# Pool, Scalar and Vector step schedule of the recurrent scan: ring refill split over steps, Pool side work placed between the two decays, chunk norm and gate slots shifted

A Trainium2 kernel in raw Bass, reviewed for correctness before it was run.

## The reference

~~~python
import numpy as np
import jax
import jax.numpy as jnp
def _softmax(x, axis=-1):
    return jax.nn.softmax(x, axis=axis)
def _gelu(x):
    return jax.nn.gelu(x, approximate=True)
def _silu(x):
    return jax.nn.silu(x)
def _sigmoid(x):
    return jax.nn.sigmoid(x)
def _layernorm(x, axis=-1, eps=1e-05):
    m = jnp.mean(x, axis=axis, keepdims=True)
    v = jnp.var(x, axis=axis, keepdims=True)
    return (x - m) / jnp.sqrt(v + eps)
def _scatter_add(tgt, idx, src, axis=0):
    return tgt.at[idx].add(src)
def _segment_sum(src, seg, n):
    return jax.ops.segment_sum(src, seg, n)
kernel_name = 'mk_sandwich_d1_jaxref_r8_02f88b'
def setup_inputs(seed: int=0):
    np.random.seed(seed)
    _w = jnp.asarray
    def _L0_attn_setup():
        import jax, jax.numpy as jnp
        import numpy as np
        DIM = 128
        D_INNER = 128
        N_STATE = 32
        N_BLOCKS = 4
        TOP_K = 2
        ROUTER_TEMP = 1.0
        INIT_BETA_BIAS = 2.0
        BATCH = 16
        T = 256
        def _xavier(key, shape):
            fan_out, fan_in = shape
            lim = jnp.sqrt(6.0 / (fan_in + fan_out))
            return jax.random.uniform(key, shape, jnp.float32, -lim, lim)
        def _cell_scan(x_rnn, W_router, W_kv, W_beta, b_beta, W_q):
            Tt, batch, D = x_rnn.shape
            n, nb = (N_STATE, N_BLOCKS)
            xf = x_rnn.reshape(Tt * batch, D)
            logits = (xf @ W_router.T).reshape(Tt, batch, nb) / ROUTER_TEMP
            kv = (xf @ W_kv.T).reshape(Tt, batch, nb, 2, n)
            beta = jax.nn.sigmoid((xf @ W_beta.T).reshape(Tt, batch, nb, n) + b_beta)
            q = (xf @ W_q.T).reshape(Tt, batch, n)
            S0 = jnp.zeros((batch, nb, n, n), x_rnn.dtype)
            rows = jnp.arange(batch)[:, None]
            def step(S, inp):
                logits_t, k_t, v_t, beta_t, q_t = inp
                _, idx = jax.lax.top_k(logits_t, TOP_K)
                mask = jnp.zeros_like(logits_t).at[rows, idx].set(1.0)
                sm = jax.nn.softmax(logits_t, axis=-1)
                uw = mask * sm
                uw = uw / (uw.sum(-1, keepdims=True) + 1e-08)
                kn = k_t / (jnp.linalg.norm(k_t, axis=-1, keepdims=True) + 1e-06)
                retrieved = jnp.einsum('bnij,bnj->bni', S, kn)
                delta = v_t - retrieved
                outer = delta[..., :, None] * kn[..., None, :]
                S_upd = jnp.tanh(beta_t[..., None] * S + outer)
                w = uw[..., None, None]
                S_new = (1.0 - w) * S + w * S_upd
                Sq = jnp.einsum('bnij,bj->bni', S_new, q_t)
                block_out = Sq * (Sq * jax.nn.sigmoid(Sq))
                out_t = jnp.einsum('bn,bnd->bd', sm, block_out)
                return (S_new, out_t)
            S_final, outs = jax.lax.scan(step, S0, (logits, kv[..., 0, :], kv[..., 1, :], beta, q))
            return (outs, S_final)
        def _reference_tuple_inner(x, W_in, W_router, W_kv, W_beta, b_beta, W_q, W_out):
            x_proj = jax.nn.silu(x @ W_in.T)
            x_rnn = jnp.transpose(x_proj, (1, 0, 2))
            cell_out, S_final = _cell_scan(x_rnn, W_router, W_kv, W_beta, b_beta, W_q)
            y = jnp.transpose(cell_out, (1, 0, 2)) @ W_out.T
            return (y, S_final)
        key = jax.random.key(seed)
        ks = jax.random.split(key, 7)
        x = jax.random.normal(ks[0], (BATCH, T, DIM), jnp.float32)
        W_in = _xavier(ks[1], (D_INNER, DIM))
        W_router = _xavier(ks[2], (N_BLOCKS, D_INNER))
        W_kv = _xavier(ks[3], (N_BLOCKS * 2 * N_STATE, D_INNER))
        W_beta = _xavier(ks[4], (N_BLOCKS * N_STATE, D_INNER))
        b_beta = jnp.full((N_BLOCKS, N_STATE), INIT_BETA_BIAS, jnp.float32)
        W_q = _xavier(ks[5], (N_STATE, D_INNER))
        W_out = _xavier(ks[6], (DIM, N_STATE))
        return {'x': x, 'W_in': W_in, 'W_router': W_router, 'W_kv': W_kv, 'W_beta': W_beta, 'b_beta': b_beta, 'W_q': W_q, 'W_out': W_out}
    _L0_attn_in = _L0_attn_setup()
    def _L0_ffn_setup():
        import jax, jax.numpy as jnp
        import numpy as np
        D_IN, D_HID = (128, 512)
        def _ternary(key, shape):
            return jax.random.randint(key, shape, -1, 2).astype(jnp.float32)
        def _tlin(x, w, s):
            return jnp.einsum('bsi,oi->bso', x, w) * s
        key = jax.random.key(seed)
        ks = jax.random.split(key, 12)
        inv = lambda fan: 1.0 / np.sqrt(fan).astype(np.float32)
        return {'x': jax.random.normal(ks[0], (4, 256, D_IN), dtype=jnp.float32), 'w1_w': _ternary(ks[1], (D_HID, D_IN)), 'w1_s': jax.random.uniform(ks[2], (D_HID,), dtype=jnp.float32) * inv(D_IN), 'w2_w': _ternary(ks[3], (D_HID, D_IN)), 'w2_s': jax.random.uniform(ks[4], (D_HID,), dtype=jnp.float32) * inv(D_IN), 'h1_w': _ternary(ks[5], (D_HID, D_HID)), 'h1_s': jax.random.uniform(ks[6], (D_HID,), dtype=jnp.float32) * inv(D_HID), 'h2_w': _ternary(ks[7], (D_HID, D_HID)), 'h2_s': jax.random.uniform(ks[8], (D_HID,), dtype=jnp.float32) * inv(D_HID), 'w3_w': _ternary(ks[9], (D_IN, D_HID)), 'w3_s': jax.random.uniform(ks[10], (D_IN,), dtype=jnp.float32) * inv(D_HID)}
    _L0_ffn_in = _L0_ffn_setup()
    _d = {'L0_attn_x': _L0_attn_in['x'], 'L0_attn_W_in': _L0_attn_in['W_in'], 'L0_attn_W_router': _L0_attn_in['W_router'], 'L0_attn_W_kv': _L0_attn_in['W_kv'], 'L0_attn_W_beta': _L0_attn_in['W_beta'], 'L0_attn_b_beta': _L0_attn_in['b_beta'], 'L0_attn_W_q': _L0_attn_in['W_q'], 'L0_attn_W_out': _L0_attn_in['W_out'], 'L0_ffn_w1_w': _L0_ffn_in['w1_w'], 'L0_ffn_w1_s': _L0_ffn_in['w1_s'], 'L0_ffn_w2_w': _L0_ffn_in['w2_w'], 'L0_ffn_w2_s': _L0_ffn_in['w2_s'], 'L0_ffn_h1_w': _L0_ffn_in['h1_w'], 'L0_ffn_h1_s': _L0_ffn_in['h1_s'], 'L0_ffn_h2_w': _L0_ffn_in['h2_w'], 'L0_ffn_h2_s': _L0_ffn_in['h2_s'], 'L0_ffn_w3_w': _L0_ffn_in['w3_w'], 'L0_ffn_w3_s': _L0_ffn_in['w3_s']}
    _x0 = _d['L0_attn_x']
    _d['L0_attn_x'] = jax.random.normal(jax.random.fold_in(jax.random.key(seed), 1), (8, 512, 128), dtype=_x0.dtype)
    del _x0
    return _d
def reference(L0_attn_x, L0_attn_W_in, L0_attn_W_router, L0_attn_W_kv, L0_attn_W_beta, L0_attn_b_beta, L0_attn_W_q, L0_attn_W_out, L0_ffn_w1_w, L0_ffn_w1_s, L0_ffn_w2_w, L0_ffn_w2_s, L0_ffn_h1_w, L0_ffn_h1_s, L0_ffn_h2_w, L0_ffn_h2_s, L0_ffn_w3_w, L0_ffn_w3_s):
    def _L0_attn_ref(x, W_in, W_router, W_kv, W_beta, b_beta, W_q, W_out):
        import jax, jax.numpy as jnp
        import numpy as np
        DIM = 128
        D_INNER = 128
        N_STATE = 32
        N_BLOCKS = 4
        TOP_K = 2
        ROUTER_TEMP = 1.0
        INIT_BETA_BIAS = 2.0
        BATCH = 16
        T = 256
        def _xavier(key, shape):
            fan_out, fan_in = shape
            lim = jnp.sqrt(6.0 / (fan_in + fan_out))
            return jax.random.uniform(key, shape, jnp.float32, -lim, lim)
        def _cell_scan(x_rnn, W_router, W_kv, W_beta, b_beta, W_q):
            Tt, batch, D = x_rnn.shape
            n, nb = (N_STATE, N_BLOCKS)
            xf = x_rnn.reshape(Tt * batch, D)
            logits = (xf @ W_router.T).reshape(Tt, batch, nb) / ROUTER_TEMP
            kv = (xf @ W_kv.T).reshape(Tt, batch, nb, 2, n)
            beta = jax.nn.sigmoid((xf @ W_beta.T).reshape(Tt, batch, nb, n) + b_beta)
            q = (xf @ W_q.T).reshape(Tt, batch, n)
            S0 = jnp.zeros((batch, nb, n, n), x_rnn.dtype)
            rows = jnp.arange(batch)[:, None]
            def step(S, inp):
                logits_t, k_t, v_t, beta_t, q_t = inp
                _, idx = jax.lax.top_k(logits_t, TOP_K)
                mask = jnp.zeros_like(logits_t).at[rows, idx].set(1.0)
                sm = jax.nn.softmax(logits_t, axis=-1)
                uw = mask * sm
                uw = uw / (uw.sum(-1, keepdims=True) + 1e-08)
                kn = k_t / (jnp.linalg.norm(k_t, axis=-1, keepdims=True) + 1e-06)
                retrieved = jnp.einsum('bnij,bnj->bni', S, kn)
                delta = v_t - retrieved
                outer = delta[..., :, None] * kn[..., None, :]
                S_upd = jnp.tanh(beta_t[..., None] * S + outer)
                w = uw[..., None, None]
                S_new = (1.0 - w) * S + w * S_upd
                Sq = jnp.einsum('bnij,bj->bni', S_new, q_t)
                block_out = Sq * (Sq * jax.nn.sigmoid(Sq))
                out_t = jnp.einsum('bn,bnd->bd', sm, block_out)
                return (S_new, out_t)
            S_final, outs = jax.lax.scan(step, S0, (logits, kv[..., 0, :], kv[..., 1, :], beta, q))
            return (outs, S_final)
        def _reference_tuple_inner(x, W_in, W_router, W_kv, W_beta, b_beta, W_q, W_out):
            x_proj = jax.nn.silu(x @ W_in.T)
            x_rnn = jnp.transpose(x_proj, (1, 0, 2))
            cell_out, S_final = _cell_scan(x_rnn, W_router, W_kv, W_beta, b_beta, W_q)
            y = jnp.transpose(cell_out, (1, 0, 2)) @ W_out.T
            return (y, S_final)
        return _reference_tuple_inner(x, W_in, W_router, W_kv, W_beta, b_beta, W_q, W_out)[0]
    def _L0_ffn_ref(x, w1_w, w1_s, w2_w, w2_s, h1_w, h1_s, h2_w, h2_s, w3_w, w3_s):
        import jax, jax.numpy as jnp
        import numpy as np
        D_IN, D_HID = (128, 512)
        def _ternary(key, shape):
            return jax.random.randint(key, shape, -1, 2).astype(jnp.float32)
        def _tlin(x, w, s):
            return jnp.einsum('bsi,oi->bso', x, w) * s
        h = jax.nn.silu(_tlin(x, w1_w, w1_s)) * _tlin(x, w2_w, w2_s)
        h = jax.nn.gelu(_tlin(h, h1_w, h1_s), approximate=False)
        h = jax.nn.gelu(_tlin(h, h2_w, h2_s), approximate=False)
        return _tlin(h, w3_w, w3_s)
    x = L0_attn_x
    x = x + _layernorm(_L0_attn_ref(_layernorm(x, axis=-1), L0_attn_W_in, L0_attn_W_router, L0_attn_W_kv, L0_attn_W_beta, L0_attn_b_beta, L0_attn_W_q, L0_attn_W_out), axis=-1)
    x = x + _layernorm(_L0_ffn_ref(_layernorm(x, axis=-1), L0_ffn_w1_w, L0_ffn_w1_s, L0_ffn_w2_w, L0_ffn_w2_s, L0_ffn_h1_w, L0_ffn_h1_s, L0_ffn_h2_w, L0_ffn_h2_s, L0_ffn_w3_w, L0_ffn_w3_s), axis=-1)
    return x
_drawn_inputs = setup_inputs
def setup_inputs(seed=0):
    import zlib
    import numpy as np
    out = dict(_drawn_inputs(seed))
    spreads = {'L0_attn_b_beta': (2.0, 0.2)}
    factors = {}
    for name, (base, spread) in spreads.items():
        noise = np.random.default_rng([zlib.crc32(name.encode()), seed]).standard_normal(out[name].shape)
        drawn = base * np.exp(spread * noise) if base else spread * noise
        out[name] = jnp.asarray(drawn.astype(out[name].dtype))
    for name, factor in factors.items():
        out[name] = (out[name] * factor).astype(out[name].dtype)
    return out
~~~

## The kernel before

This version passed the check below.

Parts that the change does not touch are left out, as marked.

~~~python
import concourse.bass as bass
from concourse import mybir
from contextlib import ExitStack
F32 = mybir.dt.float32
ALU = mybir.AluOpType
ACT = mybir.ActivationFunctionType
AX = mybir.AxisListType
def some(count):
    return not isinstance(count, int) or count > 0
class Count:
    def __init__(self, eng, sem, per_turn, base=0):
        self.eng, self.sem, self.per_turn, self.base, self.n = eng, sem, per_turn, base, 0
    def inc(self, ins):
        self.n += 1
        ins.then_inc(self.sem, 1)
    def wait(self, turn):
        self.eng.wait_ge(self.sem, turn * self.per_turn + (self.base + self.n))
    def close(self):
        assert self.n == self.per_turn, (self.n, self.per_turn)
def sandwich(nc, x, W_inT, W_kqrT, W_vT, W_betaT, b_beta, W_out_rows, w1T, w2T, h1T, h2T, w3T,
             w1_s, w2_s, h1_s, h2_s, w3_s, ident_in, own_seq_in, out):
    B, T, D = x.shape
    P = 128
    NB = 4
    N = 32
    IG = P // (B * NB)
    NI = N // IG
    HI = NI // 2
    TQ = T // P
    KQ = NB * N + N + NB
    CH = 32
    GR = CH // 2
    NC = T // CH
    BH = B // 4
    SR = 4
    HID = w1T.shape[1]
    MH = HID // P
    EPS = 1e-5
    with ExitStack() as ctx:
        def sb(name, shape):
            return ctx.enter_context(nc.sbuf_tensor(name, shape, F32))
        def sem(name):
            return ctx.enter_context(nc.semaphore(name))
        kn_d = nc.dram_tensor("kn_scratch", (B, NB, T, N), F32, kind="Internal").ap()
        q_d = nc.dram_tensor("q_scratch", (B, T, N), F32, kind="Internal").ap()
# ... lines 46 to 66 left out
        minus_half = sb("minus_half", [P, 16])
        v_all = sb("v_all", [P, NI, T + GR])
        beta_all = sb("beta_all", [P, NI, T + GR])
        r_all = sb("r_all", [P, 3, T + GR])
        w_out = sb("w_out", [P, NI, D])
        own_seq = sb("own_seq", [P, B])
        REG = 30600
# ... lines 74 to 86 left out
        QB = TQ * B
# ... lines 88 to 121 left out
        q_ring = carve(CH, N)
        beta_ring = carve(NI, CH)
        w_ring = carve(2, CH)
        S = carve(SR, NI, N)
        Pk = carve(CH, NI, N + 1)
        delta = carve(NI)
        outer = carve(NI, N)
        bS = carve(NI, N)
        pre = carve(NI, N)
        U = carve(NI, N)
        G = carve(NI, N)
# ... lines 133 to 138 left out
        TK = B * CH
# ... lines 140 to 159 left out
        PS = ctx.enter_context(nc.psum_tensor("PS", [P, 8, 512], F32))
# ... lines 161 to 198 left out
        padded = sem("padded")
        ring_in = [sem(f"ring_in{h}") for h in range(2)]
        filled = [sem(f"filled{h}") for h in range(2)]
        state0 = sem("state0")
        blended = [sem(f"blended{h}") for h in range(2)]
        Pk_ready = [sem(f"Pk_ready{h}") for h in range(2)]
        delta_ready = [sem(f"delta_ready{h}") for h in range(2)]
        outer_ready = [sem(f"outer_ready{h}") for h in range(2)]
        bS_ready = [sem(f"bS_ready{h}") for h in range(2)]
        pre_ready = [sem(f"pre_ready{h}") for h in range(2)]
        U_ready = [sem(f"U_ready{h}") for h in range(2)]
        G_ready = [sem(f"G_ready{h}") for h in range(2)]
        q_used = sem("q_used")
        sq_psum = [sem(f"sq_psum{h}") for h in range(2)]
        sq_a_ready = [sem(f"sq_a_ready{h}") for h in range(2)]
        sq_b_ready = [sem(f"sq_b_ready{h}") for h in range(2)]
# ... lines 215 to 243 left out
        PROJ_WEIGHTS = 16 * 6
        FFN_WEIGHTS = 16 * 12
        PAIRS = B // 2
        block = ctx.enter_context(nc.Block())
        @block.sync
        def _(sync):
            def load_x(b, p):
                sync.dma_start(x_in[:, p], x[bass.ds(b, 1)].rearrange("o (q p) d -> p (o q) d", p=P)
                               ).then_inc(x_loaded[p], 16)
            def spread(b, p):
                own = bass.ds(b * NB * IG, NB * IG)
                sync.wait_ge(v_staged, b + 1)
                sync.dma_start(v_all[own, :, 0:T], v_st[:, p]).then_inc(v_stored[p], 16)
                sync.wait_ge(beta_staged, b + 1)
                sync.dma_start(beta_all[own, :, 0:T], beta_st[:, p]).then_inc(beta_stored[p], 16)
            load_x(0, 0)
            for dst, src in ((ident[:, :], ident_in), (w_in[:, :], W_inT)):
# ... lines 261 to 281 left out
            def store_kq(q):
# ... lines 283 to 286 left out
                sync.dma_start(q_d[:, q * P:(q + 1) * P, :].rearrange("b p j -> p b j"),
                               kq_st[:, tiles, NB * N:NB * N + N]).then_inc(kq_stored, 16)
            def load_ring(t0, half):
                slots = slice(half * GR, (half + 1) * GR)
                sync.dma_start(kn_ring[:, slots].rearrange("p t j -> p (t j)"),
                               kn_d[:, :, bass.ds(t0, GR), :].rearrange("b n t j -> (b n) (t j)")
                               .unsqueeze(1).to_broadcast([B * NB, IG, GR * N])).then_inc(ring_in[half], 16)
                sync.dma_start(q_ring[:, slots].rearrange("p t j -> p (t j)"),
                               q_d[:, bass.ds(t0, GR), :].rearrange("b t j -> b (t j)")
                               .unsqueeze(1).to_broadcast([B, NB * IG, GR * N])).then_inc(ring_in[half], 16)
            def load_xt(c):
                for b in range(B):
                    sync.dma_start(xt[(b % 4) * CH:(b % 4 + 1) * CH, b // 4],
                                   x[b, bass.ds(c * CH, CH), :]).then_inc(xt_in, 16)
            def store_out(c):
                for b in range(B):
                    sync.dma_start(out[b, bass.ds(c * CH, CH), :],
                                   o_st[(b % 4) * CH:(b % 4 + 1) * CH, b // 4]).then_inc(out_stored, 16)
            def load_next(k, half):
                sync.wait_ge(q_used, k * CH + (half + 1) * GR + SR)
                load_ring((k + 1) * CH + half * GR, half)
            store_kq(0)
# ... lines 309 to 329 left out
                sync.wait_ge(o_staged, k - 1)
                store_out(k - 2)
            sync.wait_ge(o_staged, NC)
            store_out(NC - 1)
            sync.wait_ge(out_stored, 16 * B * NC)
        RING_LOADS = 16 * 2
        psY = PS[:, 2, 0:BH * D].rearrange("p (b d) -> p b d", d=D)
        psO = PS[:, 3, 0:BH * D].rearrange("p (b d) -> p b d", d=D)
        HALF = [slice(h * HI, (h + 1) * HI) for h in range(2)]
        @block.gpsimd
        def _(pool):
            nc.gpsimd.memset(minus_half[:, :], -0.5).then_inc(consts_set, 1)
            pool.wait_ge(consts_set, 1)
            def ln_rstd(b):
                pool.wait_ge(var_ready, b + 1)
                nc.gpsimd.tensor_tensor(rstd, var_eps, minus_half[:, 0:TQ], ALU.pow).then_inc(rstd_ready, 1)
            def squares_and_beta(b, p):
                pool.wait_ge(kq_staged, b * 2 + 2)
                pool.wait_ge(beta_tanh, b + 1)
                nc.gpsimd.tensor_tensor(
                    kn_st[:, bass.ds(b, TQ, B)].rearrange("p q n j -> p q (n j)"),
                    kq_st[:, bass.ds(b, TQ, B), 0:NB * N], kq_st[:, bass.ds(b, TQ, B), 0:NB * N], ALU.mult
                    ).then_inc(ksq_ready, 1)
                nc.gpsimd.tensor_scalar(beta_st[:, p], beta_th[:, p], 0.5, 0.5, ALU.mult, ALU.add
                                        ).then_inc(beta_staged, 1)
            for b in range(3):
                ln_rstd(b)
            for tile in (v_all, beta_all, r_all):
                nc.gpsimd.memset(tile[:, :, T:], 0.0).then_inc(padded, 1)
            with pool.Fori(0, PAIRS - 2) as pair:
                for p in range(2):
                    ln_rstd(pair * 2 + (p + 3))
                    squares_and_beta(pair * 2 + p, p)
            for b in range(B - 4, B):
                if b + 3 < B:
                    ln_rstd(b + 3)
                squares_and_beta(b, b % 2)
            for p in range(2):
                pool.wait_ge(v_stored[p], 16 * PAIRS)
                pool.wait_ge(beta_stored[p], 16 * PAIRS)
            pool.wait_ge(r_ready, 3)
            pool.wait_ge(padded, 3)
            pool.wait_ge(state0, 1)
            def refill(t0, half):
                sl = slice(half * GR, (half + 1) * GR)
                nc.gpsimd.tensor_copy(Pk[:, sl, :, N].rearrange("p t i -> p i t"), v_all[:, :, bass.ds(t0, GR)])
                nc.gpsimd.tensor_copy(beta_ring[:, :, sl], beta_all[:, :, bass.ds(t0, GR)])
                nc.gpsimd.tensor_copy(w_ring[:, :, sl], r_all[:, 0:2, bass.ds(t0, GR)]).then_inc(filled[half], 1)
            def state_q(slot, v):
                pool.wait_ge(blended[1], v)
                nc.gpsimd.tensor_tensor(
                    Pq[slot // GR][:, :, slot % GR, :].rearrange("p j i -> p i j"), S[:, slot % SR],
                    q_ring[:, slot].unsqueeze(1).to_broadcast([P, NI, N]), ALU.mult).then_inc(q_used, 1)
            def pool_steps(k):
                for s in range(CH):
                    v = k * CH + (s + 1)
                    if s % GR == 0:
                        pool.wait_ge(filled[s // GR], k + 1)
                    for h in range(2):
                        pool.wait_ge(blended[h], v)
                        nc.gpsimd.tensor_tensor(bS[:, HALF[h]], S[:, (s - 1) % SR, HALF[h]],
                                                beta_ring[:, HALF[h], s].unsqueeze(2).to_broadcast([P, HI, N]),
                                                ALU.mult).then_inc(bS_ready[h], 1)
                    if s == 1:
                        if some(k):
                            pool.wait_ge(sq_psum[0], k)
                        pool.wait_ge(ring_in[0], (k + 1) * RING_LOADS)
                    if s == GR + 1:
                        if some(k):
                            pool.wait_ge(sq_psum[1], k)
                        pool.wait_ge(ring_in[1], (k + 1) * RING_LOADS)
                    if s or some(k):
                        state_q((s - 1) % CH, v)
                    if s == GR + 1:
                        refill(k * CH + CH, 0)
                    if s == 1:
                        if some(k):
                            refill(k * CH + GR, 1)
                    for at, n, c in ((16, 0, k), (22, 1, k), (25, 2, k - 1)):
                        if s == at and some(c):
                            inv_sqrt(n, c)
                    if s == 18 and some(k):
                        residual(k)
                    if 27 <= s < 27 + MH and some(k):
                        up_product(s - 27, k)
                    if s == 31 and some(k - 1):
                        result(k - 1)
            def inv_sqrt(n, c):
                pool.wait_ge(cvar_ready[n], c)
                nc.gpsimd.tensor_tensor(crs[:, n], cve[:, n], minus_half[:, 0:BH], ALU.pow).then_inc(scale_ready[n], 1)
                pool.wait_ge(scale_ready[n], c)
                nc.gpsimd.tensor_tensor(shift[:, n], minus_mean[:, n], crs[:, n], ALU.mult).then_inc(crs_ready[n], 1)
            def residual(c):
                pool.wait_ge(yn_ready, c)
                pool.wait_ge(xt_in, c * (16 * B))
                if some(c - 1):
                    pool.wait_ge(x1_saved, c - 1)
                nc.gpsimd.tensor_tensor(x1, xt, yn, ALU.add).then_inc(x1_ready, 1)
            def result(c):
                pool.wait_ge(on_ready, c)
                if some(c - 1):
                    pool.wait_ge(out_stored, (c - 1) * (16 * B))
                pool.wait_ge(x1_saved, c)
                nc.gpsimd.tensor_tensor(o_st, x1_old, on, ALU.add).then_inc(o_staged, 1)
            def up_product(m, c):
                pool.wait_ge(gate_ready[m], c)
                pool.wait_ge(up_ready[m], c)
                nc.gpsimd.tensor_tensor(u[:, m], gate_t[:, m % 2], up[:, m % 2], ALU.mult).then_inc(u_ready[m], 1)
            for half in range(2):
                refill(half * GR, half)
            pool_steps(0)
            pool_steps(1)
            with pool.Fori(2, NC) as k:
                pool_steps(k)
            state_q(CH - 1, T + 1)
            inv_sqrt(2, NC - 1)
            inv_sqrt(0, NC)
            result(NC - 1)
            residual(NC)
            inv_sqrt(1, NC)
            for m in range(MH):
                up_product(m, NC)
            inv_sqrt(2, NC)
            result(NC)
        @block.scalar
        def _(act):
            def copy_xnT(b):
                act.wait_ge(xnT_psum, b + 1)
                nc.scalar.activation(xnT, PS[:, 0, :], ACT.Copy).then_inc(xnT_ready, 1)
            def silu_tanh(b):
                act.wait_ge(xp_psum, b + 1)
                nc.scalar.activation(sg, PS[:, 1, :], ACT.Tanh, scale=0.5).then_inc(sg_ready, 1)
            def stage_v(b, p, pair):
                act.wait_ge(v_psum, b + 1)
                if some(pair):
                    act.wait_ge(v_stored[p], pair * 16)
                nc.scalar.activation(v_st[:, p], PS[:, 2, :], ACT.Copy, scale=-0.5).then_inc(v_staged, 1)
            def stage_kq_beta(b, p, pair):
                act.wait_ge(weights_in, PROJ_WEIGHTS)
                act.wait_ge(kq_psum, b + 1)
                for k in range(2):
                    nc.scalar.activation(kq_st[:, bass.ds(b + 2 * k * B, 2, B), :],
                                         PS[:, 4 + k, 0:2 * KQ].rearrange("p (q c) -> p q c", q=2),
                                         ACT.Copy, scale=0.5).then_inc(kq_staged, 1)
                act.wait_ge(beta_psum, b + 1)
                if some(pair):
                    act.wait_ge(beta_stored[p], pair * 16)
                nc.scalar.activation(beta_th[:, p], PS[:, 3, :], ACT.Tanh, bias=bb_half[:, 0:1], scale=0.25
                                     ).then_inc(beta_tanh, 1)
            def act_project(b, p, pair):
                silu_tanh(b)
                if some(b):
                    before = (b - 1, 1 - p, pair - 1 + p)
# ... lines 483 to 503 left out
            nc.scalar.activation(r_tok[:, 2].rearrange("p (t n) g -> p t n g", n=NB),
                                 soft.unsqueeze(3).to_broadcast([P, QB, NB, IG]), ACT.Copy
                                 ).then_inc(soft_spread, 1)
            for k in range(3):
                act.wait_ge(r_psum, k + 1)
                nc.scalar.activation(r_all[:, k, 0:T], PS[:, k, :], ACT.Copy, scale=0.5 if k == 2 else 1.0
                                     ).then_inc(r_ready, 1)
            act.wait_ge(state0, 1)
            def keep(h, s, v):
                act.wait_ge(blended[h], v)
                nc.scalar.activation(G[:, HALF[h]], S[:, (s - 1) % SR, HALF[h]], ACT.Copy,
                                     scale=w_ring[:, 1, s:s + 1]).then_inc(G_ready[h], 1)
            def squash(h, v):
                act.wait_ge(pre_ready[h], v)
                nc.scalar.activation(U[:, HALF[h]], pre[:, HALF[h]], ACT.Tanh).then_inc(U_ready[h], 1)
            def sq_tanh_of(half, c):
                act.wait_ge(sq_psum[half], c)
                nc.scalar.activation(sq_th.rearrange("p t i -> p (t i)"), PS[:, half, 0:GR * NI], ACT.Tanh, scale=0.5)
                nc.scalar.activation(sq_a.rearrange("p t i -> p (t i)"), PS[:, half, 0:GR * NI], ACT.Square
# ... lines 523 to 532 left out
                        act.wait_ge(bo_ready[half], c)
                ins = nc.scalar.activation(bo_own[:, :, b], bo, ACT.Copy, scale=own_seq[:, b:b + 1])
                if b == B - 1:
                    ins.then_inc(bo_spread, 1)
            def copy_x1nT(c):
                act.wait_ge(x1nT_psum, c)
                nc.scalar.activation(x1nT, PS[:, 2, 0:TK], ACT.Copy).then_inc(x1nT_ready, 1)
            def save_x1(c):
                act.wait_ge(x1_ready, c)
                if some(c - 1):
                    act.wait_ge(o_staged, c - 1)
                nc.scalar.activation(x1_old, x1, ACT.Copy).then_inc(x1_saved, 1)
            def gate(m, c):
                act.wait_ge(gate_psum[m], c)
                nc.scalar.activation(gate_th[:, m % 2], PS[:, 4 + m % 2, 0:TK], ACT.Tanh,
                                     scale=s1_half[:, m:m + 1]).then_inc(gate_tanh[m], 1)
                nc.scalar.activation(up[:, m % 2], PS[:, 6 + m % 2, 0:TK], ACT.Copy).then_inc(up_ready[m], 1)
            def gelu(dst, psum, ready, scale, m, c):
                act.wait_ge(psum[m], c)
                nc.scalar.activation(dst[:, m], PS[:, 4 + m, 0:TK], ACT.Gelu, scale=scale[:, m:m + 1]
                                     ).then_inc(ready[m], 1)
            def act_between(s, k, c1, c2):
                if some(c2):
                    if 5 <= s < 5 + MH:
                        gelu(g1, h1_psum, g1_ready, sh1, s - 5, c2)
                    if s == 12:
                        save_x1(c2)
                    if 14 <= s < 14 + MH:
                        gelu(g2, h2_psum, g2_ready, sh2, s - 14, c2)
                    if s == 30:
                        norm_apply(2, on, psO, on_ready, c2)
                if some(c1):
                    if s == 4:
                        sq_tanh_of(1, c1)
                    if 7 <= s < 7 + B // 2:
                        for b in range(2):
                            spread_bo((s - 7) * 2 + b, c1)
                    if s == 17:
                        norm_apply(0, yn, psY, yn_ready, c1)
                    if s == 23:
                        norm_apply(1, x1n, x1, x1n_ready, c1)
                    if s == 24:
                        copy_x1nT(c1)
                    if 26 <= s < 26 + MH:
                        gate(s - 26, c1)
                if s == 22:
                    sq_tanh_of(0, k + 1)
            def act_steps(k, c1, c2):
                for s in range(CH):
                    v = k * CH + (s + 1)
                    if s % GR == 0:
                        act.wait_ge(filled[s // GR], k + 1)
                    keep(0, s, v)
                    if s or some(k):
                        squash(1, v - 1)
                    squash(0, v)
                    keep(1, s, v)
                    act_between(s, k, c1, c2)
            act.wait_ge(scaled, 1)
            act_steps(0, 0, 0)
            act_steps(1, 1, 0)
            with act.Fori(2, NC) as k:
                act_steps(k, k, k - 1)
            squash(1, T)
            save_x1(NC - 1)
            for m in range(MH):
                gelu(g1, h1_psum, g1_ready, sh1, m, NC - 1)
            sq_tanh_of(1, NC)
            for b in range(B):
                spread_bo(b, NC)
            for m in range(MH):
                gelu(g2, h2_psum, g2_ready, sh2, m, NC - 1)
            norm_apply(0, yn, psY, yn_ready, NC)
            norm_apply(2, on, psO, on_ready, NC - 1)
            norm_apply(1, x1n, x1, x1n_ready, NC)
            copy_x1nT(NC)
            for m in range(MH):
                gate(m, NC)
            for m in range(MH):
                gelu(g1, h1_psum, g1_ready, sh1, m, NC)
            save_x1(NC)
            for m in range(MH):
                gelu(g2, h2_psum, g2_ready, sh2, m, NC)
            norm_apply(2, on, psO, on_ready, NC)
        @block.vector
        def _(dve):
            def norm_variance(b, p, pair):
                dve.wait_ge(x_loaded[p], pair * 16 + 16)
# ... lines 621 to 630 left out
            def normalize(b, p):
                dve.wait_ge(rstd_ready, b + 1)
                for q in range(TQ):
                    last = nc.vector.tensor_scalar(xn[:, p, q], x_in[:, p, q], mv[:, p, q, 0:1], rstd[:, q:q + 1],
                                                   ALU.subtract, ALU.mult)
                last.then_inc(xn_ready, 1)
            def silu(b, p):
                dve.wait_ge(sg_ready, b + 1)
                nc.vector.scalar_tensor_tensor(out=xpT[:, p], in0=sg, scalar=1.0, in1=PS[:, 1, :], op0=ALU.add,
                                               op1=ALU.mult).then_inc(xp_ready, 1)
            norm_variance(0, 0, 0)
            normalize(0, 0)
            norm_variance(1, 1, 0)
            dve.wait_ge(weights_in, PROJ_WEIGHTS)
            nc.vector.tensor_scalar(bb_half[:, :], bb[:, :], 0.5, None, ALU.mult).then_inc(bb_ready, 1)
            with dve.Fori(0, PAIRS - 1) as pair:
                for p in range(2):
# ... lines 648 to 661 left out
            link(nc.vector.tensor_reduce(lmax, lg, AX.X, ALU.max))
            nc.vector.tensor_tensor(ld, lg, lmax.unsqueeze(2).to_broadcast([P, QB, NB]), ALU.subtract
                                    ).then_inc(ld_ready, 1)
            dve.wait_ge(nrm_ready, 1)
            link(nc.vector.tensor_scalar(nrm_eps, nrm, 1e-6, None, ALU.add))
            link(nc.vector.reciprocal(rnrm, nrm_eps))
            for q in range(TQ):
                tiles = slice(q * B, (q + 1) * B)
                nc.vector.tensor_tensor(
                    kn_st[:, tiles].rearrange("p b n j -> p (b n) j"),
                    kq_st[:, tiles, 0:NB * N].rearrange("p b (n j) -> p b n j", j=N),
                    rnrm[:, q * B * NB:(q + 1) * B * NB].rearrange("p (b n) -> p b n", n=NB).unsqueeze(3)
                    .to_broadcast([P, B, NB, N]), ALU.mult).then_inc(kn_staged, 1)
            for n in range(NB):
                link(nc.vector.memset(wins[:, :, n:n + 1], float(n)))
# ... lines 677 to 685 left out
            link(nc.vector.reciprocal(lsrec, lsum))
            nc.vector.tensor_tensor(soft, lexp, lsrec.unsqueeze(2).to_broadcast([P, QB, NB]), ALU.mult
                                    ).then_inc(soft_ready, 1)
            dve.wait_ge(soft_ready, 1)
            link(nc.vector.tensor_tensor(uw, mask, soft, ALU.mult))
            link(nc.vector.tensor_reduce(usum, uw, AX.X, ALU.add))
            link(nc.vector.tensor_scalar(usum_e, usum, 1e-8, None, ALU.add))
            link(nc.vector.reciprocal(urec, usum_e))
            link(nc.vector.tensor_tensor(
                r_tok[:, 0].rearrange("p (t n) g -> p t n g", n=NB), uw.unsqueeze(3).to_broadcast([P, QB, NB, IG]),
                urec.unsqueeze(2).unsqueeze(3).to_broadcast([P, QB, NB, IG]), ALU.mult))
            nc.vector.tensor_scalar(r_tok[:, 1], r_tok[:, 0], -1.0, 1.0, ALU.mult, ALU.add).then_inc(r_tok_ready, 1)
            dve.wait_ge(ffn_weights_in, FFN_WEIGHTS)
            nc.vector.tensor_scalar(s1_half[:, :], s1[:, :], 0.5, None, ALU.mult).then_inc(setup, 1)
            dve.wait_ge(setup, 1)
            nc.vector.tensor_tensor(s12[:, :], s1_half[:, :], s2[:, :], ALU.mult).then_inc(setup, 1)
            dve.wait_ge(setup, 2)
            for m in range(MH):
                nc.vector.tensor_scalar(h1[:, m], h1[:, m], s12[:, m:m + 1], None, ALU.mult)
                last = nc.vector.tensor_tensor(w3[:, m], w3[:, m], s3[:, :], ALU.mult)
            last.then_inc(scaled, 1)
            dve.wait_ge(kq_stored, 2 * 16 * TQ)
# ... lines 708 to 712 left out
            for h in range(2):
                nc.vector.memset(S[:, :, HALF[h]], 0.0).then_inc(blended[h], 1)
            nc.vector.memset(outer, 0.0).then_inc(q_used, SR)
            def product(h, s, v):
                dve.wait_ge(blended[h], v)
                nc.vector.tensor_tensor(Pk[:, s, HALF[h], 0:N], S[:, (s - 1) % SR, HALF[h]],
                                        kn_ring[:, s].unsqueeze(1).to_broadcast([P, HI, N]), ALU.mult
                                        ).then_inc(Pk_ready[h], 1)
            def retrieve(h, s, v):
                dve.wait_ge(Pk_ready[h], v)
                nc.vector.tensor_reduce(delta[:, HALF[h]], Pk[:, s, HALF[h]], AX.X, ALU.add, negate=True
                                        ).then_inc(delta_ready[h], 1)
            def outer_product(h, s, v):
                dve.wait_ge(delta_ready[h], v)
                nc.vector.tensor_tensor(outer[:, HALF[h]], delta[:, HALF[h]].unsqueeze(2).to_broadcast([P, HI, N]),
                                        kn_ring[:, s].unsqueeze(1).to_broadcast([P, HI, N]), ALU.mult
                                        ).then_inc(outer_ready[h], 1)
            def add_decayed(h, v):
                dve.wait_ge(outer_ready[h], v)
                dve.wait_ge(bS_ready[h], v)
                nc.vector.tensor_tensor(pre[:, HALF[h]], outer[:, HALF[h]], bS[:, HALF[h]], ALU.add
                                        ).then_inc(pre_ready[h], 1)
            def blend(h, s, v):
                dve.wait_ge(U_ready[h], v)
                dve.wait_ge(G_ready[h], v)
                if h == 0:
                    dve.wait_ge(q_used, v)
                nc.vector.scalar_tensor_tensor(out=S[:, s % SR, HALF[h]], in0=U[:, HALF[h]],
                                               scalar=w_ring[:, 0, s:s + 1], in1=G[:, HALF[h]],
                                               op0=ALU.mult, op1=ALU.add).then_inc(blended[h], 1)
            def readout(n, half, c):
                if n == 0:
                    dve.wait_ge(sq_a_ready[half], c)
                    nc.vector.scalar_tensor_tensor(out=sq_b, in0=sq_th, scalar=1.0, in1=sq_a, op0=ALU.add, op1=ALU.mult
                                                   ).then_inc(sq_b_ready[half], 1)
                if n == 1:
                    dve.wait_ge(sq_b_ready[half], c)
                    nc.vector.tensor_tensor(bo[:, :, half * GR:(half + 1) * GR].rearrange("p i t -> p t i"), sq_b,
                                            r_all[:, 2, bass.ds(c * CH - CH + half * GR, GR)].unsqueeze(2)
                                            .to_broadcast([P, GR, NI]), ALU.mult).then_inc(bo_ready[half], 1)
            def norm_stats(n, src, bh, ready, c):
                if bh == 0:
                    dve.wait_ge(ready, c)
                ins = nc.vector.bn_stats(cst[:, n, bh], src[:, bh])
                if bh == BH - 1:
                    ins.then_inc(stats_ready[n], 1)
            def norm_aggr(n, c):
                dve.wait_ge(stats_ready[n], c)
                nc.vector.memset(gate_v[:, :], 0.0)
                for bh in range(BH):
                    last = nc.vector.bn_aggr(cmv[:, n, bh], cst[:, n, bh])
                last.then_inc(aggr_ready[n], 1)
            def norm_var(n, c):
                dve.wait_ge(aggr_ready[n], c)
                nc.vector.tensor_scalar(minus_mean[:, n], cmv[:, n, :, 0], -1.0, None, ALU.mult)
                nc.vector.tensor_scalar(cve[:, n], cmv[:, n, :, 1], EPS, None, ALU.add).then_inc(cvar_ready[n], 1)
            def gate_product(m, c):
                dve.wait_ge(gate_tanh[m], c)
                nc.vector.scalar_tensor_tensor(out=gate_t[:, m % 2], in0=gate_th[:, m % 2], scalar=1.0,
                                               in1=PS[:, 4 + m % 2, 0:TK], op0=ALU.add, op1=ALU.mult
                                               ).then_inc(gate_ready[m], 1)
            def dve_between(s, slot, k, c1, c2):
                at = (s, slot)
                if some(c1):
                    if at in ((5, 1), (6, 0)):
                        readout(1 - slot, 1, c1)
                    if at in ((14, 0), (14, 1)):
                        norm_stats(0, psY, slot, y_psum, c1)
                    if at == (15, 0):
                        norm_aggr(0, c1)
                    if at == (15, 1):
                        norm_var(0, c1)
                    if at in ((19, 1), (20, 0)):
                        norm_stats(1, x1, 1 - slot, x1_ready, c1)
                    if at == (20, 1):
                        norm_aggr(1, c1)
                    if at == (21, 0):
                        norm_var(1, c1)
                    if 27 <= s < 27 + MH and slot == 0:
                        gate_product(s - 27, c1)
                if some(c2):
                    if at in ((21, 1), (22, 0)):
                        norm_stats(2, psO, 1 - slot, o_psum, c2)
                    if at == (22, 1):
                        norm_aggr(2, c2)
                    if at == (23, 0):
                        norm_var(2, c2)
                if at in ((24, 0), (24, 1)):
                    readout(slot, 0, k + 1)
            def dve_steps(k, c1, c2):
                for s in range(CH):
                    first = not some(k) and s == 0
                    v = k * CH + (s + 1)
                    before = (s - 1) % CH
                    if s % GR == 0:
                        dve.wait_ge(filled[s // GR], k + 1)
                        dve.wait_ge(ring_in[s // GR], (k + 1) * RING_LOADS)
                    product(0, s, v)
                    if not first:
                        outer_product(1, before, v - 1)
                    retrieve(0, s, v)
                    if not first:
                        add_decayed(1, v - 1)
                    outer_product(0, s, v)
                    dve_between(s, 0, k, c1, c2)
                    add_decayed(0, v)
                    if not first:
                        blend(1, before, v - 1)
                    dve_between(s, 1, k, c1, c2)
                    product(1, s, v)
                    blend(0, s, v)
                    retrieve(1, s, v)
            dve_steps(0, 0, 0)
            dve_steps(1, 1, 0)
            with dve.Fori(2, NC) as k:
                dve_steps(k, k, k - 1)
            outer_product(1, CH - 1, T)
            add_decayed(1, T)
            blend(1, CH - 1, T)
            def last_norm(n, src, ready, c):
                for bh in range(BH):
                    norm_stats(n, src, bh, ready, c)
                norm_aggr(n, c)
                norm_var(n, c)
            for n in range(2):
                readout(n, 1, NC)
            last_norm(2, psO, o_psum, NC - 1)
            last_norm(0, psY, y_psum, NC)
            last_norm(1, x1, x1_ready, NC)
            for m in range(MH):
                gate_product(m, NC)
            last_norm(2, psO, o_psum, NC)
        @block.tensor
        def _(pe):
# ... lines 847 to 899 left out
            def sum_q(half, k):
                pe.wait_ge(q_used, k * CH + (half + 1) * GR + SR)
                if some(k):
                    pe.wait_ge(bo_ready[half], k)
                for j in range(N):
                    last = nc.tensor.matmul(PS[:, half, 0:GR * NI], ident[:, :],
                                            Pq[half][:, j].rearrange("p t i -> p (t i)"),
                                            start=(j == 0), stop=(j == N - 1))
                last.then_inc(sq_psum[half], 1)
            def project(c):
                pe.wait_ge(bo_spread, c)
# ... lines 911 to 938 left out
            def down(c):
# ... lines 940 to 945 left out
                last.then_inc(o_psum, 1)
            def pe_turn(k, c1, c2):
                if some(c1):
                    sum_q(1, k - 1)
                if some(c2):
                    hidden(h1, u, u_ready, h1_psum, c2)
                if some(c1):
                    project(c1)
                if some(c2):
                    hidden(h2, g1, g1_ready, h2_psum, c2)
                if some(c2):
                    down(c2)
                sum_q(0, k)
                if some(c1):
                    transpose_x1n(c1)
                    gate_up(c1)
            pe_turn(0, 0, 0)
            pe_turn(1, 1, 0)
# ... lines 964 to 975 left out
def kernel(L0_attn_x, L0_attn_W_in, L0_attn_W_router, L0_attn_W_kv, L0_attn_W_beta, L0_attn_b_beta,
# ... lines 977 to 981 left out
    B, _, D = L0_attn_x.shape
    NB, N = L0_attn_b_beta.shape
    IG = 4
# ... lines 985 to 990 left out
    arrays = {
# ... lines 992 to 997 left out
        "W_out_rows": np.tile(W_out_rows, (B * NB, 1)),
# ... lines 999 to 1007 left out
        "w3_s": np.tile(np.asarray(L0_ffn_w3_s), (128, 1)),
# ... lines 1009 to 1013 left out
    for name, a in arrays.items():
        a = np.ascontiguousarray(a)
        feeds[name + "_dram"] = a
        args.append(nc.dram_tensor(name + "_dram", a.shape, mybir.dt.from_np(a.dtype), kind="ExternalInput").ap())
    args.append(nc.dram_tensor("out_dram", np.asarray(L0_attn_x).shape, F32, kind="ExternalOutput").ap())
# ... lines 1019 to 1022 left out
~~~

## The change

The change spreads the Pool engine's side work over the scan steps so that neither half of the state update waits behind a long burst. The ring refill becomes three parts issued in three consecutive steps. All side work (refill, inverse square roots, residual, up product, result) now sits between `decay(0, s, v)` and `decay(1, s, v)`, in time the second half would otherwise spend waiting. The Vector and Scalar slots for the second norm, the third norm, the readout and the gate move by a step or half a step so that each producer still comes ahead of its consumer.

~~~diff
--- before.py
+++ after.py
@@ -369,52 +369,54 @@
                 pool.wait_ge(beta_stored[p], 16 * PAIRS)
             pool.wait_ge(r_ready, 3)
             pool.wait_ge(padded, 3)
             pool.wait_ge(state0, 1)
-            def refill(t0, half):
+            def refill(part, t0, half):
                 sl = slice(half * GR, (half + 1) * GR)
-                nc.gpsimd.tensor_copy(Pk[:, sl, :, N].rearrange("p t i -> p i t"), v_all[:, :, bass.ds(t0, GR)])
-                nc.gpsimd.tensor_copy(beta_ring[:, :, sl], beta_all[:, :, bass.ds(t0, GR)])
-                nc.gpsimd.tensor_copy(w_ring[:, :, sl], r_all[:, 0:2, bass.ds(t0, GR)]).then_inc(filled[half], 1)
+                if part == 0:
+                    nc.gpsimd.tensor_copy(Pk[:, sl, :, N].rearrange("p t i -> p i t"), v_all[:, :, bass.ds(t0, GR)])
+                if part == 1:
+                    nc.gpsimd.tensor_copy(beta_ring[:, :, sl], beta_all[:, :, bass.ds(t0, GR)])
+                if part == 2:
+                    nc.gpsimd.tensor_copy(w_ring[:, :, sl], r_all[:, 0:2, bass.ds(t0, GR)]).then_inc(filled[half], 1)
             def state_q(slot, v):
                 pool.wait_ge(blended[1], v)
                 nc.gpsimd.tensor_tensor(
                     Pq[slot // GR][:, :, slot % GR, :].rearrange("p j i -> p i j"), S[:, slot % SR],
                     q_ring[:, slot].unsqueeze(1).to_broadcast([P, NI, N]), ALU.mult).then_inc(q_used, 1)
+            def decay(h, s, v):
+                pool.wait_ge(blended[h], v)
+                nc.gpsimd.tensor_tensor(bS[:, HALF[h]], S[:, (s - 1) % SR, HALF[h]],
+                                        beta_ring[:, HALF[h], s].unsqueeze(2).to_broadcast([P, HI, N]),
+                                        ALU.mult).then_inc(bS_ready[h], 1)
+            def pool_between(s, k):
+                if 1 <= s < 4 and some(k):
+                    refill(s - 1, k * CH + GR, 1)
+                if GR + 1 <= s < GR + 4:
+                    refill(s - GR - 1, k * CH + CH, 0)
+                if s == 20 and some(k):
+                    residual(k)
+                for at, n, c in ((16, 0, k), (23, 1, k), (25, 2, k - 1)):
+                    if s == at and some(c):
+                        inv_sqrt(n, c)
+                if 27 <= s < 27 + MH and some(k):
+                    up_product(s - 27, k)
+                if s == 31 and some(k - 1):
+                    result(k - 1)
             def pool_steps(k):
                 for s in range(CH):
                     v = k * CH + (s + 1)
                     if s % GR == 0:
                         pool.wait_ge(filled[s // GR], k + 1)
-                    for h in range(2):
-                        pool.wait_ge(blended[h], v)
-                        nc.gpsimd.tensor_tensor(bS[:, HALF[h]], S[:, (s - 1) % SR, HALF[h]],
-                                                beta_ring[:, HALF[h], s].unsqueeze(2).to_broadcast([P, HI, N]),
-                                                ALU.mult).then_inc(bS_ready[h], 1)
-                    if s == 1:
+                    decay(0, s, v)
+                    pool_between(s, k)
+                    decay(1, s, v)
+                    if s % GR == 1:
                         if some(k):
-                            pool.wait_ge(sq_psum[0], k)
-                        pool.wait_ge(ring_in[0], (k + 1) * RING_LOADS)
-                    if s == GR + 1:
-                        if some(k):
-                            pool.wait_ge(sq_psum[1], k)
-                        pool.wait_ge(ring_in[1], (k + 1) * RING_LOADS)
+                            pool.wait_ge(sq_psum[s // GR], k)
+                        pool.wait_ge(ring_in[s // GR], (k + 1) * RING_LOADS)
                     if s or some(k):
                         state_q((s - 1) % CH, v)
-                    if s == GR + 1:
-                        refill(k * CH + CH, 0)
-                    if s == 1:
-                        if some(k):
-                            refill(k * CH + GR, 1)
-                    for at, n, c in ((16, 0, k), (22, 1, k), (25, 2, k - 1)):
-                        if s == at and some(c):
-                            inv_sqrt(n, c)
-                    if s == 18 and some(k):
-                        residual(k)
-                    if 27 <= s < 27 + MH and some(k):
-                        up_product(s - 27, k)
-                    if s == 31 and some(k - 1):
-                        result(k - 1)
             def inv_sqrt(n, c):
                 pool.wait_ge(cvar_ready[n], c)
                 nc.gpsimd.tensor_tensor(crs[:, n], cve[:, n], minus_half[:, 0:BH], ALU.pow).then_inc(scale_ready[n], 1)
                 pool.wait_ge(scale_ready[n], c)
@@ -435,9 +437,10 @@
                 pool.wait_ge(gate_ready[m], c)
                 pool.wait_ge(up_ready[m], c)
                 nc.gpsimd.tensor_tensor(u[:, m], gate_t[:, m % 2], up[:, m % 2], ALU.mult).then_inc(u_ready[m], 1)
             for half in range(2):
-                refill(half * GR, half)
+                for part in range(3):
+                    refill(part, half * GR, half)
             pool_steps(0)
             pool_steps(1)
             with pool.Fori(2, NC) as k:
                 pool_steps(k)
@@ -572,10 +575,10 @@
                     if s == 23:
                         norm_apply(1, x1n, x1, x1n_ready, c1)
                     if s == 24:
                         copy_x1nT(c1)
-                    if 26 <= s < 26 + MH:
-                        gate(s - 26, c1)
+                    if 25 <= s < 25 + MH:
+                        gate(s - 25, c1)
                 if s == 22:
                     sq_tanh_of(0, k + 1)
             def act_steps(k, c1, c2):
                 for s in range(CH):
@@ -781,25 +784,25 @@
                     if at == (15, 0):
                         norm_aggr(0, c1)
                     if at == (15, 1):
                         norm_var(0, c1)
-                    if at in ((19, 1), (20, 0)):
+                    if at in ((20, 1), (21, 0)):
                         norm_stats(1, x1, 1 - slot, x1_ready, c1)
-                    if at == (20, 1):
+                    if at == (21, 1):
                         norm_aggr(1, c1)
-                    if at == (21, 0):
+                    if at == (22, 0):
                         norm_var(1, c1)
-                    if 27 <= s < 27 + MH and slot == 0:
-                        gate_product(s - 27, c1)
+                    if 26 <= s < 26 + MH and slot == 0:
+                        gate_product(s - 26, c1)
                 if some(c2):
-                    if at in ((21, 1), (22, 0)):
+                    if at in ((22, 1), (23, 0)):
                         norm_stats(2, psO, 1 - slot, o_psum, c2)
-                    if at == (22, 1):
+                    if at == (23, 1):
                         norm_aggr(2, c2)
-                    if at == (23, 0):
+                    if at == (24, 0):
                         norm_var(2, c2)
-                if at in ((24, 0), (24, 1)):
-                    readout(slot, 0, k + 1)
+                if at in ((24, 1), (25, 0)):
+                    readout(1 - slot, 0, k + 1)
             def dve_steps(k, c1, c2):
                 for s in range(CH):
                     first = not some(k) and s == 0
                     v = k * CH + (s + 1)
~~~

## The check

The check is the build for the chip, then a run in the instruction-level simulator with its race detector on. The run must end, and the outputs must be finite and agree with the reference within bounds. The ways it can end:

A. it passes
B. a data race: two accesses to the same memory (SBUF, PSUM or DRAM) that nothing orders, a PSUM bank conflict among them
C. a semaphore race: a wait that different increments can meet, or an increment or clear that is not ordered with a wait and can change what the wait sees
D. deadlock or hang: instructions wait on each other for ever, whether the build finds the cycle, the simulator stops, or the run times out
E. NaN or inf turns up in an output or on the way
F. wrong values: finite, but they differ from the reference by more than the check allows
G. a read of memory that was never written or still holds another tile's data, or an access out of bounds
H. the build refuses the kernel: no space, an operand or instruction that the hardware rules do not allow, or a check of the builder such as low-precision accumulation
I. the chip stops the program with an error

## The review, before the run

Constants: CH=32, GR=16, NC=16, SR=4, MH=4. Step s of turn k has v = 32k+s+1. Each `blended[h]` starts at 1, so `wait_ge(blended[h], v)` means that blend(h, s-1) is done.

**Refill, half 0 (s = 17, 18, 19).** Part 0 now runs after `decay(0,17)` only, without the wait for blend(1,16). Its targets are slots 0..15. `decay(1,16)` already waited for `blended[1]` ≥ 32k+17, which is blend(1,15). That blend follows retrieve(1,15) through delta, outer, pre and U. It follows `keep(1,15)` through `G_ready`, and Pool's own `decay(1,15)` through `bS_ready`. So Pk column N, `beta_ring` and `w_ring` are free.

**Refill, half 1 (s = 1, 2, 3).** `decay(1,0)` waited for `blended[1]` ≥ 32k+1, which is blend(1,31) of the previous turn. The same chain holds.

**`filled` counts.** Only part 2 increments. `filled[0]` reaches k+2 at s=19 and the next turn waits for k+2. `filled[1]` reaches k+1 at s=3 and s=16 waits for k+1. Turn 0 uses the prologue, whose loop issues all three parts. The last refill starts at t0=512, inside the T+GR padding.

**`state_q`.** `s % GR == 1` selects s=1 and s=17, with `s // GR` 0 and 1, the same waits as before. `q_used` is still v+3 after step v, so `blend(0)` and `load_next` see the same thresholds.

**Deadlock.** A Pool wait inside `pool_between(s)` holds back `decay(1,s)`. That stops DVE at `add_decayed(1,s)` in step s+1 and ACT at `squash(1,s)` in step s+1. Every awaited event must therefore come by the end of step s:
- s=16 needs `norm_var(0)` at DVE (15,1).
- s=20 needs `yn_ready` from ACT s=17 and `x1_saved` from s=12.
- s=23 needs DVE (22,0); s=25 needs DVE (24,0).
- s=27+m needs DVE (26+m,0) and ACT 25+m.
- s=31 needs ACT s=30.

In the other direction, DVE (20,1) waits for the residual at Pool s=20, which needs only blend(0,19). ACT s=23 waits for `crs_ready[1]` from Pool s=23, which needs blend(0,22). No cycle appears.

**DVE slots.** The order stats, aggr, var is kept for n=1 at (20,1), (21,0), (21,1), (22,0), and for n=2 at (22,1), (23,0), (23,1), (24,0). With `readout(1 - slot, ...)`, (24,1) gives n=0 and (25,0) gives n=1. `sq_th` and `sq_a` are not rewritten until ACT s=4 of the next turn.

**`gate_t`.** gate_product(m) at (26+m,0) follows add_decayed(1,25+m), hence Pool `decay(1,25+m)`. That decay now comes after up_product(m-2) in the same Pool step.

**`up`, the least trusted place.** ACT gate(m) at s=25+m writes `up[:, m % 2]`, and Pool reads that buffer in up_product(m-2), also at s=25+m. ACT has waited through `pre_ready[0]` for `decay(0,25+m)` only, and the up product comes after that decay. The step chain that ordered the pair earlier is gone.

What remains is `act.wait_ge(gate_psum[m], c)`, fed by the PE's gate/up routine, which is not shown. The unchanged tail runs `gate(m, NC)` for all m with no step chain. There, gate(2) against up_product(0) on `up`, and gate_product(2) against up_product(0) on `gate_t`, can be ordered only through the PE. Since that tail passed the race detector, the PE must wait on `u_ready[m-2]` or an equivalent before the matmuls for m. The same wait orders the loop. It adds no cycle: Pool's up_product(m-2) needs only blend(0,24+m), DVE (24+m,0) and ACT 23+m.

**PSUM.** The Trainium skill's PSUM page makes two engines on one bank and quadrant an error. gate_product(m) reads bank 4+m%2 while ACT gate(m+1) uses the other bank of each pair. psO (bank 3) is read by DVE at 22 to 23 and by ACT at 30, after `o_psum`. Bank 2 passes from `yn` to the transpose through `x1n_ready`.

**Build and numerics.** Shapes, dtypes and arithmetic are unchanged. Helpers used in `pool_between` are defined before `pool_steps` is called.

Chances: A 88%, B 6%, C 1%, D 3%, E 0.3%, F 0.8%, G 0.4%, H 0.4%, I 0.1%.

Forecast: A

## The result

The version passed the check.

## Why

The version passed the check. Below, v = 32k+s+1, and `blended[h]` starts at 1, so reaching v means that half h of step s-1 is blended.

**Refill of half 0, s = 17 to 19.** Part 0 now precedes `decay(1,17)` and that step's `state_q`. The order comes from `decay(1,16)`, whose `pool.wait_ge(blended[h], v)` asks for 32k+17, so blend(1,15) is done. Every reader of slots 0 to 15 lies before it: `retrieve` through delta, outer and pre, `keep` through `G_ready`, the Pool decay through `bS_ready`. There is no slack. Starting these parts at s = GR, before `decay(1,16)`, would guarantee `blended[1]` only at 32k+16, and part 0 could overwrite column N while `retrieve(1,15)` reads it (not run).

**`filled`.** Only part 2 has `.then_inc(filled[half], 1)`. Parts 0 and 1 precede it in Pool order, now by up to two steps. The counts hold: `filled[0]` is k+2 after s=19, `filled[1]` is k+1 after s=3, and the prologue loop issues all three parts.

**Residual and second norm.** Residual moved to s=20, and `norm_stats(1, x1, ...)` moved to (20,1). The second move is needed. At (19,1), DVE would wait for `x1_ready` ahead of blend(0,19). Pool would reach the residual only after `decay(0,20)`, which waits for blend(0,19). That is a cycle (not run).

**Waits between the decays.** In step s the Pool side work precedes `decay(1,s)`, which DVE needs at `add_decayed(1, v - 1)` in step s+1, ahead of slot (s+1,0). A producer at (s+1,0) would therefore hang. Each of these producers comes earlier:
- `norm_var(0)` at (15,1) for s=16
- `norm_var(1)` at (22,0) for s=23
- `norm_var(2)` at (24,0) for s=25
- `gate_product(m)` at (26+m,0) for s=27+m
- ACT s=30 for `result` at s=31

Moving `inv_sqrt(2, ...)` to s=23 would close a cycle through `decay(1,23)` (not run).

**Readout order.** The slots (24,1) and (25,0) give n=0, then n=1, because the call became `readout(1 - slot, 0, k + 1)`. Keeping `slot` would put n=1 first. DVE would then wait for `sq_b_ready[0]`, which only its own later n=0 raises (not run).

**Gate buffers.** ACT `gate(m)` at 25+m reuses the half of `gate_th` that `gate_product(m-2)` read at (24+m,0). `squash(0,25+m)` waits for `pre_ready[0]`, which DVE raises after that slot. For `gate_t`, (26+m,0) follows `add_decayed(1,25+m)`, hence `decay(1,25+m)`, which now follows `up_product(m-2)`. For `up`, no step chain orders the write against Pool's read in `up_product(m-2)`. Only `act.wait_ge(gate_psum[m], c)` can do it, through PE. The unchanged tail `gate(m, NC)` has the same dependence and passed the race detector before the change.

**Not settled.** The PE gate/up routine is among the lines left out, so the wait behind `gate_psum[m]` is inferred from two passes. No run shows whether the new schedule is faster.

## On a chip

Not run on a chip. The Trainium skill's PSUM page says that two engines on one bank and quadrant at once raise an error, and its GPSIMD page says that consecutive Pool instructions are no barrier between the cores. The printed Scalar and Vector code separates the banks by semaphore or bank number (most PE routines are left out), and the refill parts, decays and `state_q` each stay on their own partitions, so nothing shown points to a failure, but real engine timing and any gain in speed are untested.

## The review in hindsight

The forecast was right. Two steps decided it. One was the rule that a wait in `pool_between(s)` holds back `decay(1,s)`, so that "Every awaited event must therefore come by the end of step s", followed by a list of each producer's slot. The other was noticing that the step chain no longer orders `up` and closing the gap with the unchanged tail, which has no chain either and had passed the race detector.

There are two small gaps. The review covers `gate_t` and `up` but says nothing of `gate_th`, the third buffer indexed by `m % 2`. It is safe because `gate` and `gate_product` moved by the same single step. For `filled` the review counts increments but does not say what covers parts 0 and 1, which carry no increment of their own; Pool order ahead of part 2 does.

The review also found the DVE (20,1) wait free of a cycle without saying that the old slot (19,1) would have closed one.

## What to carry to other kernels

When side work moves between two instructions that another engine needs, every wait inside it acquires a deadline: list each awaited event with its slot and check that nothing it needs comes at or after the first point held up by the second instruction. When one slot moves, re-derive the order for every double buffer between the moved producer and its consumers, because a chain of steps that ordered them by accident may be gone. When slot numbers select the order of two dependent calls, write out which call each slot now makes.
